# A change to a kernel

A Trainium2 kernel in raw Bass. Each change is traced through the code before it is run; then its result is given, and at the end why.

## The inputs

From the reference program:

~~~python
kernel_name = 'mk_lm_tower_d1_tok_ids768_r4_01feb7'
~~~

The reference program's inputs, by name, type and shape:

~~~text
x: int32 [8, 1024]
L0_tok_weight: float32 [50257, 192]
L0_attn_Wq: float32 [192, 192]
L0_attn_Wk: float32 [192, 192]
L0_attn_Wv: float32 [192, 192]
L0_attn_Wo: float32 [192, 192]
L0_ffn_W1_w: float32 [192, 576]
L0_ffn_W1_b: float32 [576]
L0_ffn_W2_w: float32 [192, 192]
L0_ffn_W2_b: float32 [192]
L0_ffn_r_w: float32 [192, 8]
L0_ffn_r_b: float32 [8]
L0_ffn_fc_w: float32 [8, 192, 768]
L0_ffn_fc_b: float32 [8, 768]
L0_ffn_proj_w: float32 [8, 768, 192]
L0_ffn_proj_b: float32 [8, 192]
L0_ffn_ln1_w: float32 [192]
L0_ffn_ln1_b: float32 [192]
L0_ffn_ln2_w: float32 [192]
L0_ffn_ln2_b: float32 [192]
~~~

## The kernel

This version passes the check below. Parts that the changes do not touch are left out, as marked.

~~~python
import concourse.bass as bass
from concourse import mybir
from contextlib import ExitStack
B, N, D = 8, 1024, 192
HEADS, DH = 12, 16
P = 128
GROUP = 4
G = HEADS // GROUP
TT = N // P
HALF = 512
NH = N // HALF
KD = 96
KT = D // KD
# ... lines 14 to 22 left out
LOWEST = -3.0e38
LN_EPS, GLOBAL_EPS = 1e-5, 1e-12
SCORE_SCALE, CHANNEL_SCALE = DH ** -0.5, N ** -0.5
# ... lines 26 to 32 stand in the diff
def key_tiles(half):
    return range(4 * (half + 1))
def diagonal(half, kt):
    return kt // 4 == half
def first_column(half, kt):
    return max(0, P * kt - HALF * half)
def max_tiles(half):
    return [(t, h, c) for t in range(4 * half, 4 * half + 4) for h in range(GROUP) for c in range(t // 4 + 1)]
class Order:
    BANKED = {"QK": "prep", "V": "prep", "XT": "prep", "SHIFT": "side", "SUMS": "side", "NORM": "side", "OUT": "side"}
    def __init__(self):
        self.jobs, self.count = [], {}
    def add(self, kind, **what):
        self.jobs.append((kind, what | {"before": dict(self.count)}))
        self.tally(kind)
        if kind in self.BANKED:
            self.tally(self.BANKED[kind])
    def tally(self, kind):
        self.count[kind] = self.count.get(kind, 0) + 1
def max_jobs(o, g, half, ahead):
    for t, h, c in max_tiles(half):
        yield lambda t=t, h=h, c=c: o.add("MAX", g=g, t=t, h=h, c=c, ahead=ahead)
    yield lambda: o.add("NEGATE", g=g, half=half)
def step(o, g, maxi, prep, next_ln, outs):
    for half in range(NH):
# ... lines 58 to 79 left out
        kts = list(key_tiles(half))
        maxima = list(max_jobs(o, maxi, half, 1)) if maxi is not None else []
        every, slots = len(maxima), GROUP * len(kts)
        for i in range(len(kts) + 1):
            if i < len(kts):
                for h in range(GROUP):
                    o.add("SCORE", g=g, half=half, kt=kts[i], h=h)
                    while every - len(maxima) < (GROUP * i + h + 1) * every // slots:
                        maxima.pop(0)()
                    while side and side[0][0] == GROUP * i + h:
# ... lines 90 to 95 stand in the diff
                    o.tally("DIAGONAL")
        assert not side
        o.add("EVAC", g=g, half=half)
    o.tally("UNIT")
def tail_order():
    o = Order()
    o.add("SUMS", g=G - 1, half=1)
    o.add("NORM", g=G - 1, half=1)
# ... lines 104 to 132 left out
    for half in range(NH):
# ... lines 134 to 137 left out
def batch_order(first, last):
    o = Order()
    units = list(range(G)) + [None if last else g for g in range(G - 1)]
    for g in range(G):
        step(o, units[g], units[g + 1], units[g + 2], g == 0 and not last, g == 0 and not first)
# ... lines 143 to 174 stand in the diff
    for order, times in parts:
        out.append((times if times > 1 else None, first, order, dict(start)))
        first += times
        for kind, n in order.count.items():
            start[kind] = start.get(kind, 0) + n * times
    return out
class Numbers:
    def __init__(self, start, per, loop, eng=None):
        self.start, self.per, self.loop, self.eng, self.held = start, per, loop, eng, {}
    def __call__(self, kind, what, each=1, more=0):
        fixed = each * (self.start.get(kind, 0) + what["before"].get(kind, 0)) + more
        per = each * self.per.get(kind, 0)
        if not per or isinstance(self.loop, int):
            return fixed
# ... lines 189 to 204 stand in the diff
    nc.disable_value_cache = True
    HEAD = head_order()
# ... lines 207 to 214 stand in the diff
            return whole.enter_context(nc.sbuf_tensor(name, shape, dt))
        hid = keep("hid", [P, B * TT, D], f32)
        ident = keep("ident", [P, P], f32)
        minus_half = keep("minus_half", [P, TT], f32)
        stat = keep("stat", [P, TT, nc.vector.BN_STATS_DIM], f32)
        mean_var = keep("mean_var", [P, TT, 2], f32)
# ... lines 221 to 226 stand in the diff
                        work(order, Numbers(start, order.count, b, eng), b + first if first else b)
                else:
                    work(order, Numbers(start, {}, 0), first)
        def wait(eng, sem, value):
            if not isinstance(value, int) or value > 0:
                eng.wait_ge(sem, value)
        attn = ExitStack()
        with attn:
            def sb(name, shape, dt):
                return attn.enter_context(nc.sbuf_tensor(name, shape, dt))
            def pb(name, shape, dt=f32):
                return attn.enter_context(nc.psum_tensor(name, shape, dt))
            def sem(name):
                return attn.enter_context(nc.semaphore(name))
            ids = sb("ids", [P, B * TT], i32)
# ... lines 242 to 244 left out
            xT = sb("xT", [KD, KT, N], f32)
# ... lines 246 to 268 left out
            ids_in = sem("ids_in")
            weights_in = sem("weights_in")
            gathered = [sem(f"gathered{b}") for b in range(B)]
            landed = sem("landed")
            const_pool = sem("const_pool")
            const_dve = sem("const_dve")
            stats_done = sem("stats_done")
            rstd_done = sem("rstd_done")
# ... lines 277 to 298 left out
            passed = {eng: sem(f"passed_{name}") for name, eng in
                      (("vector", nc.vector), ("gpsimd", nc.gpsimd))}
            def run(eng, work):
                run_stretches(eng, work, HEAD, STRETCHES)
            def apart(eng):
                eng.sem_inc(passed[eng], 1)
# ... lines 305 to 307 left out
            def _(sp):
                sp.dma_start(ids[:, :], tok).then_inc(ids_in, 16)
                for dst, src in ((wqk_sb, wqk), (wv_sb, wv), (wo_sb, wo)):
                    sp.dma_start(dst[:], src).then_inc(weights_in, 16)
                sp.wait_ge(const_dve, 4)
                def work(order, before, b):
                    for kind, w in order.jobs:
                        if kind == "STACK":
                            sp.wait_ge(part3_done, before("QK", w))
                            for s in range(SLOTS):
                                for dst, which, row in ((qs, Q_PARTS[s], 0), (ks, K_PARTS[s], P // 2)):
                                    sp.dma_start(dst[DH * s:DH * (s + 1), w["g"], :, :],
                                                 part[which][row:row + P // 2, :]).then_inc(stacked, 16)
                        if kind == "SHIFT":
                            sp.wait_ge(side_drained, before("side", w, 1, 2))
                            for r in range(SHIFT):
                                sp.dma_start(qs[STACK + r:STACK + r + 1, w["g"], :, half_of(w)],
                                             shift_row[GROUP * r:GROUP * (r + 1), :]).then_inc(shifted, 16)
# ... lines 326 to 331 stand in the diff
                pool.memset(mask[:, :], 0.0).then_inc(const_pool, 1)
                pool.memset(minus_half[:, :], -0.5).then_inc(const_pool, 1)
# ... lines 334 to 336 left out
                                       pattern=[[-1, P]], channel_multiplier=1).then_inc(const_pool, 1)
                pool.affine_select(out=pick[:, :], in_=pick[:, :], compare_op=ALU.not_equal, fill=1.0, base=-DH,
# ... lines 339 to 355 stand in the diff
                            pool.wait_ge(stats_done, before("LN", w, 2 * TT, 2 * TT))
                            apart(pool)
                            pool.tensor_scalar(rstd[:, :], mean_var[:, :, 1], LN_EPS, None, ALU.add).then_inc(rstd_done, 1)
                            pool.wait_ge(rstd_done, before("LN", w, 2, 1))
                            pool.tensor_tensor(rstd[:, :], rstd[:, :], minus_half[:, :], ALU.pow).then_inc(rstd_done, 1)
                        if kind == "QK":
                            c = half_of(w)
                            pool.wait_ge(prep_drained, before("prep", w, 1, 2))
                            apart(pool)
                            pool.tensor_copy(part[1][:, c], rest[:, w["half"], :]).then_inc(part2_done, 1)
                            pool.wait_ge(part2_done, before("QK", w, 1, 1))
                            pool.tensor_tensor(part[2][:, c], rest[:, w["half"], :], part[1][:, c], ALU.subtract).then_inc(part3_done, 1)
                        if kind == "SUMS":
                            pool.wait_ge(side_drained, before("side", w, 1, 2))
                            apart(pool)
# ... lines 371 to 373 left out
                        if kind == "SCORE" and diagonal(w["half"], w["kt"]) and w["h"] == GROUP - 1:
                            pool.wait_ge(exp_done, before("SCORE", w, 1, 3))
                            c = first_column(w["half"], w["kt"])
                            tile = prob[:, w["before"].get("BLOCK", 0) % PROBS, :, c:c + P]
# ... lines 378 to 384 stand in the diff
                act.sem_inc(o_evacuated, 1)
                act.wait_ge(weights_in, 16 * 3)
                act.wait_ge(const_dve, 4)
                def work(order, before, b):
                    for kind, w in late(order.jobs, ("XT", "QK", "SHIFT", "EVAC"), 2):
                        if kind == "XT":
                            act.wait_ge(prep_filled, before("prep", w, 1, 1))
                            act.activation(xT[:, w["k"], half_of(w)], prep_ps[0:KD, :], ACT.Copy).then_inc(prep_drained, 1)
                        if kind == "QK":
                            wait(act, stacked, before("STACK", w, STACK_DMAS))
                            act.wait_ge(prep_filled, before("prep", w, 1, 1))
                            act.activation(part[0][:, half_of(w)], prep_ps[:, :], ACT.Copy).then_inc(part1_done, 1)
                        if kind == "SHIFT":
                            wait(act, shifted, before("SHIFT", w, SHIFT_DMAS))
                            act.wait_ge(side_filled, before("side", w, 1, 1))
                            act.activation(shift_row[:, :], side_ps16[0:SHIFT * GROUP, 0:HALF], ACT.Copy).then_inc(side_drained, 1)
                        if kind == "SCORE":
                            c = first_column(w["half"], w["kt"])
                            if w["h"] == 0:
                                act.wait_ge(value_done, before("BLOCK", w, 1, 1))
                            act.wait_ge(score_filled, before("SCORE", w, 1, 1))
                            act.activation(prob[:, w["before"].get("BLOCK", 0) % PROBS, w["h"], c:HALF],
                                           score_ps[:, w["before"].get("SCORE", 0) % 2, c:HALF],
                                           ACT.Exp, scale=SCORE_SCALE).then_inc(exp_done, 1)
                        if kind == "EVAC":
                            act.wait_ge(side_drained, before("side", w, 1, 1))
                            act.wait_ge(value_done, before("VALUE", w, 1, PROBS))
                            act.activation(on[:, w["g"], half_of(w)], o_ps[:, :], ACT.Copy).then_inc(o_evacuated, 1)
                run(act, work)
            @block.vector
            def _(dve):
                dve.memset(v[:, :, :, :, DH:VW], 1.0).then_inc(const_dve, 1)
                dve.memset(ks[STACK:STACK + SHIFT, :, :, :], 1.0).then_inc(const_dve, 1)
                dve.memset(o_ps[:, :], 0.0).then_inc(const_dve, 1)
                dve.memset(maxima[:, :, :, :], LOWEST).then_inc(const_dve, 1)
                dve.sem_inc(max_drained, MAX_BANKS)
                dve.sem_inc(side_drained, 1)
                dve.sem_inc(prep_drained, 1)
                dve.wait_ge(const_dve, 4)
                dve.wait_ge(const_pool, 9)
                dve.wait_ge(weights_in, 16 * 3)
                def row(x, i):
                    return x[:, bass.ds(i, 1), :].rearrange("p a d -> p (a d)")
                def work(order, before, b):
                    for kind, w in late(order.jobs, ("QK", "V", "SUMS", "NORM", "OUT"), 2):
                        if kind == "LN":
                            nb = 0 if order is HEAD else b + 1
                            dve.wait_ge(landed, nb + 1)
                            for t in range(TT):
                                dve.bn_stats(stat[:, t, :], row(hid, TT * nb + t)).then_inc(stats_done, 1)
                            dve.wait_ge(stats_done, before("LN", w, 2 * TT, TT))
                            apart(dve)
                            for t in range(TT):
                                dve.bn_aggr(mean_var[:, t, :], stat[:, t, :]).then_inc(stats_done, 1)
                            dve.wait_ge(rstd_done, before("LN", w, 2, 2))
# ... lines 440 to 445 left out
                            dve.tensor_tensor(rest[:, w["half"], :], prep_ps[:, :], part[0][:, half_of(w)],
                                              ALU.subtract).then_inc(prep_drained, 1)
# ... lines 448 to 481 left out
                        if kind == "OUT":
                            dve.wait_ge(side_filled, before("side", w, 1, 1))
                            rows = hid[:, bass.ds(TT * (b - w["late"]) + 2 * w["pair"], 2), :]
# ... lines 485 to 488 left out
            def _(pe):
                pe.sem_inc(value_done, PROBS)
                pe.wait_ge(const_pool, 9)
                pe.wait_ge(const_dve, 4)
# ... lines 493 to 495 left out
                def work(order, before, b):
                    for kind, w in order.jobs:
                        if kind in ("XT", "QK", "V"):
                            if kind == "XT" and w["k"] == 0 and w["half"] == 0:
                                pe.wait_ge(ln_done, before("LN", w, TT))
# ... lines 501 to 576 left out
        nrm = keep("nrm", [P, B * TT, D], f32)
        row_stats = keep("row_stats", [P, B * TT, nc.vector.BN_STATS_DIM], f32)
        channel = ExitStack()
        with channel:
            def sb(name, shape, dt=f32):
                return channel.enter_context(nc.sbuf_tensor(name, shape, dt))
            def pb(name, shape):
                return channel.enter_context(nc.psum_tensor(name, shape, f32))
            def sem(name):
                return channel.enter_context(nc.semaphore(name))
# ... lines 587 to 595 stand in the diff
            s_masked = sb("s_masked", [KD, KT, KD])
            s_top = sb("s_top", [KD, KT])
            s_low = sb("s_low", [KD, KT, KD])
            s_exp = sb("s_exp", [KD, KT, KD])
            s_sum = sb("s_sum", [KD, KT])
# ... lines 601 to 608 stand in the diff
            rows_ps = pb("rows_ps", [P, 2, HALF])
            out_ps = pb("out_ps", [P, 2, HALF])
            weights_in = sem("weights2_in")
            const_pool = sem("const2_pool")
            const_dve = sem("const2_dve")
            stats_done = sem("stats2a_done")
            rstd_done = sem("rstd2_done")
            ln_done = sem("ln2_done")
            kept = sem("kept")
            turned = sem("turned")
            turned_out = sem("turned_out")
            gram_filled = sem("gram_filled")
            gram_out = sem("gram_out")
            chain_filled = sem("chain_filled")
            chain_out = sem("chain_out")
            low_done = sem("low_done")
# ... lines 625 to 631 stand in the diff
            passed = {eng: sem(f"passed2_{name}") for name, eng in (("vector", nc.vector), ("gpsimd", nc.gpsimd))}
            block = channel.enter_context(nc.Block())
            def apart(eng):
# ... lines 635 to 642 stand in the diff
                    sp.dma_start(dst[:, :, :], src).then_inc(weights_in, 16)
            @block.gpsimd
            def _(pool):
# ... lines 646 to 650 left out
                pool.wait_ge(const_pool, 2)
                pool.affine_select(out=heads, in_=heads, compare_op=ALU.is_ge, fill=NEG, base=DH - 1,
# ... lines 653 to 679 stand in the diff
                            act.activation(gram[0:TALL[w["i"]], w["i"], :], gram_ps[0:TALL[w["i"]], 0:D + 1],
                                           ACT.Copy).then_inc(gram_out, 1)
                        if kind == "SCORES":
                            act.wait_ge(low_done, before("SCORES", w, 1, 1))
# ... lines 684 to 718 stand in the diff
                            for k in range(KT):
                                ins = dve.tensor_copy(mixed[0:TALL[k], k, :], chain_ps[0:TALL[k], D * k:D * (k + 1)])
                            ins.then_inc(chain_out, 1)
                        if kind == "SCORES":
                            dve.wait_ge(chain_filled, before("SCORES", w, 4, 2))
                            s_ps = chain_ps[0:KD, 0:D].rearrange("p (m e) -> p m e", m=KT)
                            dve.tensor_tensor(s_masked[:, :, :], s_ps, blocks[:, :, :], ALU.add).then_inc(chain_out, 1)
                            dve.wait_ge(chain_out, before("SCORES", w, 4, 3))
                            dve.tensor_reduce(s_top[:, :], s_masked[:, :, :], AX.X, ALU.max).then_inc(soft, 1)
                            dve.wait_ge(soft, before("SCORES", w, 4, 1))
                            dve.tensor_tensor(s_low[:, :, :], s_masked[:, :, :], s_top[:, :].unsqueeze(2).to_broadcast([KD, KT, KD]),
                                              ALU.subtract).then_inc(low_done, 1)
                            dve.wait_ge(exp2_done, before("SCORES", w, 1, 1))
                            dve.tensor_reduce(s_sum[:, :], s_exp[:, :, :], AX.X, ALU.add).then_inc(soft, 1)
                            dve.wait_ge(soft, before("SCORES", w, 4, 2))
                            dve.reciprocal(s_inv[:, :], s_sum[:, :]).then_inc(soft, 1)
                            dve.wait_ge(soft, before("SCORES", w, 4, 3))
                            dve.tensor_tensor(attend[:, :, :], s_exp[:, :, :], s_inv[:, :].unsqueeze(2).to_broadcast([KD, KT, KD]),
                                              ALU.mult).then_inc(soft, 1)
                        if kind == "TURN":
                            dve.wait_ge(chain_filled, before("TURN", w, 4, 3))
                            dve.tensor_copy(attendT[:, :, :], chain_ps[0:KD, 0:D].rearrange("p (m c) -> p m c", m=KT)).then_inc(chain_out, 1)
# ... lines 741 to 760 stand in the diff
            def _(pe):
                pe.wait_ge(weights_in, 16 * 4)
                pe.wait_ge(const_dve, 3)
                def transpose(out, in_, one):
                    return pe.matmul(out, in_, one, is_transpose=True, start=True, stop=True)
                def tile(k):
                    return slice(KD * k, KD * k + TALL[k])
                def work(order, before, b):
                    for kind, w in order.jobs:
                        if kind == "GRAM":
                            if w["i"] == 0:
                                pe.wait_ge(ln_done, before("GRAM", w, TT // 2, TT))
                            pe.wait_ge(gram_out, before("GRAM", w, 1, 1))
# ... lines 774 to 777 left out
                        if kind == "XT":
                            pe.wait_ge(turned_out, before("XT", w, 1, 1))
# ... lines 780 to 783 left out
                        if kind == "MIX":
                            pe.wait_ge(gram_out, before("MIX", w, KT, KT + 1))
                            pe.wait_ge(chain_out, before("MIX", w, 4, 1))
# ... lines 787 to 791 left out
                        if kind == "SCORES":
                            pe.wait_ge(chain_out, before("SCORES", w, 4, 2))
# ... lines 794 to 798 left out
                        if kind == "TURN":
                            pe.wait_ge(soft, before("TURN", w, 4, 4))
                            pe.wait_ge(chain_out, before("TURN", w, 4, 3))
                            for m in range(KT):
                                ins = transpose(chain_ps[0:KD, KD * m:KD * (m + 1)], attend[:, m, :], ident[0:KD, 0:KD])
                            ins.then_inc(chain_filled, 1)
                        if kind == "UNITE":
                            pe.wait_ge(chain_out, before("UNITE", w, 4, 4))
                            for k in range(KT):
                                for m in range(KT):
                                    ins = pe.matmul(chain_ps[0:TALL[k], D * k + KD * m:D * k + KD * (m + 1)],
# ... lines 810 to 836 stand in the diff
        with moe:
            def sb(name, shape, dt=f32):
                return moe.enter_context(nc.sbuf_tensor(name, shape, dt))
            def pb(name, shape):
                return moe.enter_context(nc.psum_tensor(name, shape, f32))
            def sem(name):
                return moe.enter_context(nc.semaphore(name))
            ROWS = B * TT
# ... lines 845 to 927 left out
            def _(sp):
# ... lines 929 to 937 left out
                def load(batch, parity):
                    for c in range(TOP):
                        e = sp.value_load(which_row[0:1, bass.ds(batch.times(TOP, c), 1)], min_val=0, max_val=E - 1)
                        sp.dma_start(fc[:, parity, c, :, :], fc_w[bass.ds(e, 1), :, :].rearrange("a (k p) f -> p (a k) f", p=KD)).then_inc(weights_in[parity], 16)
# ... lines 942 to 944 left out
                def work(batch, more):
                    if more:
                        sp.wait_ge(bias_done, batch.times(1, 1))
                        sp.sem_inc(passed, 1)
                        nxt = Batch(batch.pair, 1) if batch.odd == 0 else Batch(batch.pair + 1, 0)
                        load(nxt, 1 - batch.odd)
# ... lines 951 to 957 left out
            def _(pool):
# ... lines 959 to 968 left out
                def work(batch, more):
                    pool.wait_ge(x1_done, batch.times(1, 1))
                    pool.wait_ge(bias_done, batch.times(1, 1))
                    pool.tensor_tensor(nrm[:, bass.ds(batch.times(TT), TT), :], x1[:, batch.odd, :, :],
                                       pj_bias[:, batch.odd, :].unsqueeze(1).to_broadcast([P, TT, D]), ALU.add).then_inc(x1_kept, 1)
                    pool.wait_ge(stats2_done, batch.times(TT, TT))
                    rows = nrm[:, bass.ds(batch.times(TT), TT), :]
                    pool.tensor_tensor(rows, rows, ln_b[:, 2, :].unsqueeze(1).to_broadcast([P, TT, D]), ALU.mult).then_inc(finished, 1)
                    rows = hid[:, bass.ds(batch.times(TT), TT), :]
                    pool.tensor_tensor(rows, rows, ln_b[:, 3, :].unsqueeze(1).to_broadcast([P, TT, D]), ALU.add).then_inc(finished, 1)
# ... lines 979 to 983 left out
                for b in range(B):
                    pool.wait_ge(final_1, b + 1)
                    rows = nrm[:, TT * b:TT * (b + 1), :]
                    pool.tensor_tensor(rows, rows, c_b[:, :].unsqueeze(1).to_broadcast([P, TT, D]), ALU.add).then_inc(final_2, 1)
            @block.scalar
            def _(act):
# ... lines 990 to 999 left out
                def work(batch, more):
                    act.wait_ge(weights_in[batch.odd], batch.pair * LOADS + LOADS)
                    for half in range(NH):
                        for i in range(HT):
                            act.wait_ge(fc_filled, batch.times(NH * HT, HT * half + i + 1))
                            act.activation(act_h[:, i, :], fc_ps[:, i % 4, :], ACT.Gelu_apprx_tanh,
                                           bias=fcb[:, batch.odd, i // FT, i % FT:i % FT + 1]).then_inc(gelu_done, 1)
                    if more:
                        turn(batch.times(4, 4))
                turn(0)
                by_batch(act, work)
            count = [0]
            @block.vector
            def _(dve):
# ... lines 1014 to 1053 left out
                def work(batch, more):
# ... lines 1055 to 1065 left out
                    for half in range(NH):
                        for pair in range(2):
# ... lines 1068 to 1071 left out
                            rows = nrm[:, bass.ds(batch.times(TT, 2 * i), 2), :]
# ... lines 1073 to 1091 left out
                dve.wait_ge(stats2_done, ROWS)
# ... lines 1093 to 1097 left out
                for b in range(B):
                    rows = slice(TT * b, TT * (b + 1))
# ... lines 1100 to 1102 left out
            def _(pe):
# ... lines 1104 to 1112 left out
                def averages(norm, moments_at):
                    pe.wait_ge(small, moments_at)
                    pe.matmul(xt_ps[:, norm, 0:2], average[:, :], moments[:, norm, :], start=True, stop=True).then_inc(small_pe, 1)
                    pe.wait_ge(small, moments_at + 3)
                    pe.matmul(xt_ps[:, norm, 4:5], average[:, :], spread[:, norm, 1:2], start=True, stop=True).then_inc(small_pe, 1)
# ... lines 1118 to 1128 left out
                def turn(parity, x1_at, first):
                    pe.wait_ge(x1_done, x1_at)
                    for k in range(KT):
                        for half in range(NH):
                            pe.wait_ge(xt_drained, first + (NH * k + half + 1))
# ... lines 1134 to 1137 left out
                def work(batch, more):
                    p = batch.odd
                    pe.wait_ge(weights_in[p], batch.pair * LOADS + LOADS)
                    for half in range(NH):
                        if half == 0:
                            pe.wait_ge(xt_drained, batch.times(4, 6))
                        for i in range(HT):
                            pe.wait_ge(gelu_done, batch.times(NH * HT, HT * half + i + 1))
                            for k in range(KT):
                                ins = pe.matmul(fc_ps[:, i % 4, :], fc[:, p, i // FT, k, P * (i % FT):P * (i % FT + 1)],
                                                x1T[:, k, HALF * half:HALF * (half + 1)], start=k == 0, stop=k == KT - 1)
                            ins.then_inc(fc_filled, 1)
                        if half == NH - 1 and more:
                            turn(1 - p, batch.times(1, 2), batch.times(4, 4))
                        pe.wait_ge(scaled, batch.times(TOP, TOP))
                        pe.wait_ge(gelu_done, batch.times(NH * HT, HT * (half + 1) + 4))
                        for pair in range(2):
                            pe.wait_ge(z_drained, batch.times(4, 2 * half + pair + 1))
                            for t in range(2):
                                c = 2 * pair + t
                                for i in range(HT):
                                    ins = pe.matmul(z_ps[:, pair, D * t:D * (t + 1)], act_h[:, i, P * c:P * (c + 1)],
                                                    pj[:, p, i // FT, i % FT, :], start=i == 0, stop=i == HT - 1)
                            ins.then_inc(z_filled, 1)
# ... lines 1162 to 1166 left out
def layout(given):
    import numpy as np
    out = {}
    ids = np.asarray(given["x"])
# ... lines 1171 to 1179 left out
    for h in range(GROUP):
        out["wo"][32 * h:32 * h + DH] = o.reshape(G, GROUP, DH, D)[:, h].transpose(1, 0, 2)
    def tall(w, b):
        rows = np.zeros((KD + 1, KT, w.shape[1]), w.dtype)
        rows[:KD] = w.reshape(KT, KD, -1).transpose(1, 0, 2)
        rows[KD, 1] = b
        return rows
    w1, b1 = np.asarray(given["L0_ffn_W1_w"]), np.asarray(given["L0_ffn_W1_b"])
# ... lines 1188 to 1194 stand in the diff
    norms = [np.asarray(given["L0_ffn_" + n]) for n in ("ln1_w", "ln1_b", "ln2_w", "ln2_b")]
    out["ln"] = np.stack(norms)
    out["ln_cols"] = np.ascontiguousarray(np.stack(norms[:2]).reshape(2, KT, KD).transpose(2, 0, 1))
    return out
def kernel(**inputs):
    import numpy as np
# ... lines 1201 to 1205 left out
    for name in INPUTS:
        a = np.ascontiguousarray(laid[name])
        arrays[f"in_{name}"] = a
        args.append(nc.dram_tensor(f"in_{name}", a.shape, mybir.dt.from_np(a.dtype), kind="ExternalInput").ap())
    args.append(nc.dram_tensor("out_rows", (B, N, D), mybir.dt.float32, kind="ExternalOutput").ap())
# ... lines 1211 to 1213 left out
~~~

## The check

Each version is built for the chip and then run in the instruction-level simulator with its race detector on. The run must end, and the outputs must be finite and agree with the reference within bounds. A version can fail by a data race, a semaphore race, a deadlock, NaN or inf, wrong values, a read of memory that it has not written, or a refusal by the build. The simulator fills memory that was never written with NaN and refuses most reads of bytes that still belong to an earlier tile.

## Change 1, to the kernel above

~~~diff
--- before.py
+++ after.py
@@ -26,7 +26,7 @@
 Q_PARTS = (0, 0, 1, 1, 0, 2)
 K_PARTS = (0, 1, 0, 1, 2, 0)
 TALL = (KD, KD + 1)
-RUN = KD
+THIRD = D // 3
 MOMENTS, VARIANCE = 1, 6
 YSUM, XMEAN, NEGTOP, CHOSEN, GATES = 13, 15, 17, 21, 22
 MOMENTS_2, VARIANCE_2, ADDEND = 23, 28, 31
@@ -90,6 +90,8 @@
                         _, kind, what = side.pop(0)
                         o.add(kind, **what)
                 o.tally("BLOCK")
+                if diagonal(half, kts[i]):
+                    o.tally("DIAGONAL_SCORES")
             if i > 0:
                 o.add("VALUE", g=g, half=half, kt=kts[i - 1], last=i == len(kts))
                 if diagonal(half, kts[i - 1]):
@@ -143,32 +145,40 @@
     return o
 def channel_head():
     o = Order()
-    o.add("LN")
+    o.add("STAT", u=0)
+    o.add("LN", u=0)
     for i in range(KT):
         o.add("GRAM", i=i)
     for i in range(4):
-        o.add("XT", k=i // NH, half=i % NH)
-    o.add("LN")
+        o.add("XT", k=i // NH, half=i % NH, u=0)
+    o.add("STAT", u=1)
+    o.add("LN", u=1)
     return o
-def channel_order(gram, norm):
+def channel_pair(last):
     o = Order()
-    o.add("MIX")
-    if gram:
-        o.add("GRAM", i=0)
-    o.add("SCORES")
-    if gram:
-        o.add("GRAM", i=1)
-    o.add("TURN")
-    o.add("UNITE")
-    for i in range(4):
-        o.add("ROWS", a=i // 2, half=i % 2)
-    if gram:
+    for u in range(2):
+        gram, norm = not (last and u), not last
+        o.add("MIX", u=u)
+        if norm:
+            o.add("STAT", u=u + 2)
+        if gram:
+            o.add("GRAM", i=0)
+        o.add("SCORES", u=u)
+        if gram:
+            o.add("GRAM", i=1)
+            o.add("XT", k=0, half=0, u=1 - u)
+        o.add("TURN", u=u)
+        if gram:
+            o.add("XT", k=0, half=1, u=1 - u)
+        o.add("UNITE", u=u)
         for i in range(4):
-            o.add("XT", k=i // NH, half=i % NH)
-    for i in range(4):
-        o.add("OUT", pair=i)
-    if norm:
-        o.add("LN")
+            if gram and i < NH:
+                o.add("XT", k=1, half=i, u=1 - u)
+            o.add("ROWS", n=i, u=u)
+        for i in range(4):
+            o.add("OUT", pair=i, u=u)
+            if norm and i == 1:
+                o.add("LN", u=u + 2)
     return o
 def stretches(head, parts):
     out, start, first = [], dict(head.count), 0
@@ -189,16 +199,12 @@
         if per not in self.held:
             self.held[per] = self.eng.snap(self.loop * per)
         return self.held[per] + fixed
-def pieces(flat):
-    out, at = [], 0
-    while at < RUN:
-        r, token = divmod(flat + at, N)
-        count = min(RUN - at, N - token)
-        if at % 64 and count > 32:
-            count = 32
-        out.append((at, count, r, token))
-        at += count
-    return out
+def rows_of(n):
+    for i in range(2):
+        for upper in range(2):
+            for r in range(3):
+                s, third = divmod(N // 64 * r + 2 * (2 * n + i) + upper, 3)
+                yield 64 * upper, i, r, third, s
 def build(nc, tok, table, wqk, wv, wo, wk2, wq2, wvT2, w2, r_w, r_b, fc_w, fc_b, pj_w, pj_b, ln, ln_cols, out):
     f32, bf16, i32, u32 = mybir.dt.float32, mybir.dt.bfloat16, mybir.dt.int32, mybir.dt.uint32
     ALU, ACT, AX = mybir.AluOpType, mybir.ActivationFunctionType, mybir.AxisListType
@@ -207,8 +213,7 @@
     STRETCHES = stretches(HEAD, [(batch_order(True, False), 1), (batch_order(False, False), B - 2),
                                  (batch_order(False, True), 1), (tail_order(), 1)])
     HEAD_2 = channel_head()
-    STRETCHES_2 = stretches(HEAD_2, [(channel_order(True, True), B - 2), (channel_order(True, False), 1),
-                                     (channel_order(False, False), 1)])
+    STRETCHES_2 = stretches(HEAD_2, [(channel_pair(False), B // 2 - 1), (channel_pair(True), 1)])
     whole = ExitStack()
     with whole:
         def keep(name, shape, dt):
@@ -221,6 +226,8 @@
         rstd = keep("rstd", [P, TT], f32)
         def run_stretches(eng, work, head, parts):
             work(head, Numbers({}, {}, 0), 0)
+            run_batches(eng, work, parts)
+        def run_batches(eng, work, parts):
             for batches, first, order, start in parts:
                 if batches:
                     with eng.Fori(0, batches) as b:
@@ -326,6 +333,18 @@
                 run(sp, work)
             @block.gpsimd
             def _(pool):
+                def gather(tiles):
+                    for i in tiles:
+                        pool.indirect_dma_start(
+                            out=hid[:, i, :], out_offset=None, in_=table,
+                            in_offset=bass.IndirectOffsetOnAxis(ap=ids[:, i:i + 1].bitcast(u32), axis=0)
+                        ).then_inc(gathered[i // TT], 16)
+                def land(batches):
+                    for b in batches:
+                        pool.wait_ge(gathered[b], 16 * TT)
+                        pool.sem_inc(landed, 1)
+                pool.wait_ge(ids_in, 16)
+                gather(range(TT))
                 pool.memset(ident[:, :], 0.0).then_inc(const_pool, 1)
                 pool.memset(identb[:, :], 0.0).then_inc(const_pool, 1)
                 pool.memset(pick[:, :], 0.0).then_inc(const_pool, 1)
@@ -339,17 +358,6 @@
                                    pattern=[[-32, GROUP]], channel_multiplier=1).then_inc(const_pool, 1)
                 pool.affine_select(out=mask[:, HALF - P:HALF], in_=mask[:, HALF - P:HALF], compare_op=ALU.is_ge,
                                    fill=NEG, base=0, pattern=[[-1, P]], channel_multiplier=1).then_inc(const_pool, 1)
-                pool.wait_ge(ids_in, 16)
-                for b in range(B):
-                    for t in range(TT):
-                        i = TT * b + t
-                        pool.indirect_dma_start(
-                            out=hid[:, i, :], out_offset=None, in_=table,
-                            in_offset=bass.IndirectOffsetOnAxis(ap=ids[:, i:i + 1].bitcast(u32), axis=0)
-                        ).then_inc(gathered[b], 16)
-                for b in range(B):
-                    pool.wait_ge(gathered[b], 16 * TT)
-                    pool.sem_inc(landed, 1)
                 def work(order, before, b):
                     for kind, w in order.jobs:
                         if kind == "LN":
@@ -378,7 +386,17 @@
                             apart(pool)
                             pool.affine_select(out=tile, in_=tile, compare_op=ALU.is_ge, fill=0.0, base=0,
                                                pattern=[[0, GROUP], [1, P]], channel_multiplier=-1).then_inc(masked, 1)
-                run(pool, work)
+                            if order is STRETCHES[0][2]:
+                                each = (B - 2) * TT // (G * TT)
+                                at = 2 * TT + each * w["before"].get("DIAGONAL_SCORES", 0)
+                                gather(range(at, at + each))
+                    if order is STRETCHES[0][2]:
+                        land(range(2, B))
+                land([0])
+                work(HEAD, Numbers({}, {}, 0), 0)
+                gather(range(TT, 2 * TT))
+                land([1])
+                run_batches(pool, work, STRETCHES)
             @block.scalar
             def _(act):
                 act.sem_inc(exp_done, 2)
@@ -587,9 +605,9 @@
             wq_sb = sb("wq2_sb", [KD + 1, KT, D])
             wk_sb = sb("wk2_sb", [KD + 1, KT, D])
             wvT_sb = sb("wvT2_sb", [KD, KT, D + 1])
-            w2_sb = sb("w2_sb", [KD + 1, KT, D])
+            w2_sb = sb("w2_sb", [P, 2, D])
             x = sb("x_rows", [P, TT, D + 1])
-            xT = sb("xT2", [KD + 1, KT, N])
+            xT = sb("xT2", [KD + 1, 2, KT, N])
             gram = sb("gram", [KD + 1, KT, D + 1])
             mixed = sb("mixed", [KD + 1, KT, D])
             blocks = sb("blocks", [KD, KT, KD])
@@ -601,8 +619,8 @@
             s_inv = sb("s_inv", [KD, KT])
             attend = sb("attend", [KD, KT, KD])
             attendT = sb("attendT", [KD, KT, KD])
-            united = sb("united", [KD + 1, KT, 3, 64])
-            rowsT = sb("rowsT", [KD + 1, KT, 64, 16])
+            united = sb("united", [KD + 1, KT, D])
+            rowsT = sb("rowsT", [P, 2, 64, 16])
             xt_ps = pb("xt2_ps", [P, 2, HALF])
             gram_ps = pb("gram_ps", [P, HALF])
             chain_ps = pb("chain_ps", [P, HALF])
@@ -625,7 +643,8 @@
             exp2_done = sem("exp2_done")
             soft = sem("soft")
             rows_filled = sem("rows_filled")
-            rows_out = sem("rows_out")
+            rows_out_act = sem("rows_out_act")
+            rows_out_dve = sem("rows_out_dve")
             out_filled = sem("out_filled")
             out_out = sem("out_out")
             out_stats = sem("out_stats")
@@ -635,8 +654,13 @@
                 eng.sem_inc(passed[eng], 1)
             def run(eng, work):
                 run_stretches(eng, work, HEAD_2, STRETCHES_2)
-            def norm_batch(order, before, b, w):
-                return (1 if w["before"].get("LN", 0) else 0) if order is HEAD_2 else b + 2
+            def tiles(b, w, t=0):
+                return b * (2 * TT) + (TT * w["u"] + t)
+            def outputs_of(w, first, i, r):
+                return rows_ps[first:first + THIRD, w["n"] % 2, D * i:D * (i + 1)].rearrange("p (q r) -> p r q", r=3)[:, r, :]
+            def third_of(third):
+                first = THIRD * (third % 2)
+                return rowsT[first:first + THIRD, third // 2, :, :]
             @block.sync
             def _(sp):
                 for dst, src in ((wq_sb, wq2), (wk_sb, wk2), (wvT_sb, wvT2), (w2_sb, w2)):
@@ -653,27 +677,27 @@
                                    pattern=[[0, KT], [DH, KD // DH], [0, DH]], channel_multiplier=-1).then_inc(const_pool, 1)
                 def work(order, before, b):
                     for kind, w in order.jobs:
-                        if kind == "LN":
-                            pool.wait_ge(stats_done, before("LN", w, 2 * TT, 2 * TT))
+                        if kind == "STAT":
+                            pool.wait_ge(stats_done, before("STAT", w, 2 * TT, 2 * TT))
                             apart(pool)
                             pool.tensor_scalar(rstd[:, :], mean_var[:, :, 1], LN_EPS, None, ALU.add).then_inc(rstd_done, 1)
-                            pool.wait_ge(rstd_done, before("LN", w, 2, 1))
+                            pool.wait_ge(rstd_done, before("STAT", w, 2, 1))
                             pool.tensor_tensor(rstd[:, :], rstd[:, :], minus_half[:, :], ALU.pow).then_inc(rstd_done, 1)
+                        if kind == "LN":
                             pool.wait_ge(ln_done, before("LN", w, TT, TT))
                             apart(pool)
-                            pool.tensor_copy(nrm[:, bass.ds(TT * norm_batch(order, before, b, w), TT), :],
-                                             x[:, :, 0:D]).then_inc(kept, 1)
+                            pool.tensor_copy(nrm[:, bass.ds(tiles(b, w), TT), :], x[:, :, 0:D]).then_inc(kept, 1)
                 run(pool, work)
             @block.scalar
             def _(act):
                 act.sem_inc(turned_out, 2)
                 act.sem_inc(gram_out, 1)
-                act.sem_inc(rows_out, 2)
+                act.sem_inc(rows_out_act, 2)
                 def work(order, before, b):
                     for kind, w in order.jobs:
                         if kind == "XT":
                             act.wait_ge(turned, before("XT", w, 1, 1))
-                            act.activation(xT[0:KD, w["k"], HALF * w["half"]:HALF * (w["half"] + 1)],
+                            act.activation(xT[0:KD, w["u"], w["k"], HALF * w["half"]:HALF * (w["half"] + 1)],
                                            xt_ps[0:KD, w["half"], :], ACT.Copy).then_inc(turned_out, 1)
                         if kind == "GRAM":
                             act.wait_ge(gram_filled, before("GRAM", w, 1, 1))
@@ -684,35 +708,37 @@
                             act.activation(s_exp[:, :, :], s_low[:, :, :], ACT.Exp, scale=CHANNEL_SCALE).then_inc(exp2_done, 1)
                         if kind == "ROWS":
                             act.wait_ge(rows_filled, before("ROWS", w, 1, 1))
-                            act.activation(rowsT[0:KD, w["a"], :, 8 * w["half"]:8 * (w["half"] + 1)].rearrange("p q s -> p s q"),
-                                           rows_ps[0:KD, w["half"], :].rearrange("p (s q) -> p s q", q=64),
-                                           ACT.Copy).then_inc(rows_out, 1)
+                            for first, i, r, third, srow in rows_of(w["n"]):
+                                if first:
+                                    ins = act.activation(third_of(third)[:, :, srow], outputs_of(w, first, i, r), ACT.Copy)
+                            ins.then_inc(rows_out_act, 1)
                 run(act, work)
             @block.vector
             def _(dve):
                 dve.memset(x[:, :, D:D + 1], 1.0).then_inc(const_dve, 1)
-                dve.memset(xT[KD:KD + 1, :, :], 1.0).then_inc(const_dve, 1)
-                dve.memset(rowsT[KD:KD + 1, :, :, :], 1.0).then_inc(const_dve, 1)
+                dve.memset(xT[KD:KD + 1, :, :, :], 1.0).then_inc(const_dve, 1)
+                dve.memset(rowsT[THIRD:THIRD + 1, 1, :, :], 1.0).then_inc(const_dve, 1)
                 dve.sem_inc(chain_out, 1)
                 dve.sem_inc(out_out, 2)
+                dve.sem_inc(rows_out_dve, 2)
                 dve.wait_ge(const_pool, 3)
                 def row(t, i):
                     return t[:, bass.ds(i, 1), :].rearrange("p a d -> p (a d)")
                 def work(order, before, b):
                     for kind, w in order.jobs:
-                        if kind == "LN":
-                            nb = norm_batch(order, before, b, w)
+                        if kind == "STAT":
                             for t in range(TT):
-                                dve.bn_stats(stat[:, t, :], row(hid, TT * nb + t)).then_inc(stats_done, 1)
-                            dve.wait_ge(stats_done, before("LN", w, 2 * TT, TT))
+                                dve.bn_stats(stat[:, t, :], row(hid, tiles(b, w, t))).then_inc(stats_done, 1)
+                            dve.wait_ge(stats_done, before("STAT", w, 2 * TT, TT))
                             apart(dve)
                             for t in range(TT):
                                 dve.bn_aggr(mean_var[:, t, :], stat[:, t, :]).then_inc(stats_done, 1)
+                        if kind == "LN":
                             wait(dve, turned, before("XT", w))
                             wait(dve, kept, before("LN", w))
                             dve.wait_ge(rstd_done, before("LN", w, 2, 2))
                             for t in range(TT):
-                                dve.tensor_scalar(x[:, t, 0:D], row(hid, TT * nb + t), mean_var[:, t, 0:1],
+                                dve.tensor_scalar(x[:, t, 0:D], row(hid, tiles(b, w, t)), mean_var[:, t, 0:1],
                                                   rstd[:, t:t + 1], ALU.subtract, ALU.mult).then_inc(ln_done, 1)
                         if kind == "MIX":
                             dve.wait_ge(chain_filled, before("MIX", w, 4, 1))
@@ -741,20 +767,26 @@
                         if kind == "UNITE":
                             dve.wait_ge(chain_filled, before("UNITE", w, 4, 4))
                             for k in range(KT):
-                                ins = dve.tensor_copy(united[0:TALL[k], k, :, :],
-                                                      chain_ps[0:TALL[k], D * k:D * (k + 1)].rearrange("p (q r) -> p r q", r=3))
+                                ins = dve.tensor_copy(united[0:TALL[k], k, :], chain_ps[0:TALL[k], D * k:D * (k + 1)])
                             ins.then_inc(chain_out, 1)
+                        if kind == "ROWS":
+                            dve.wait_ge(rows_filled, before("ROWS", w, 1, 1))
+                            apart(dve)
+                            for first, i, r, third, srow in rows_of(w["n"]):
+                                if not first:
+                                    ins = dve.tensor_copy(third_of(third)[:, :, srow], outputs_of(w, first, i, r))
+                            ins.then_inc(rows_out_dve, 1)
                         if kind == "OUT":
                             if w["pair"] == 0:
                                 dve.wait_ge(kept, before("MIX", w))
                             dve.wait_ge(out_filled, before("OUT", w, 1, 1))
-                            rows = nrm[:, bass.ds(TT * b + 2 * w["pair"], 2), :]
+                            rows = nrm[:, bass.ds(tiles(b, w, 2 * w["pair"]), 2), :]
                             dve.tensor_tensor(rows, out_ps[:, w["pair"] % 2, 0:2 * D].rearrange("p (t d) -> p t d", d=D), rows,
                                               ALU.add).then_inc(out_out, 1)
                             dve.wait_ge(out_out, before("OUT", w, 1, 3))
                             for t in range(2):
-                                dve.bn_stats(row(row_stats, TT * b + 2 * w["pair"] + t),
-                                             row(nrm, TT * b + 2 * w["pair"] + t)).then_inc(out_stats, 1)
+                                dve.bn_stats(row(row_stats, tiles(b, w, 2 * w["pair"] + t)),
+                                             row(nrm, tiles(b, w, 2 * w["pair"] + t))).then_inc(out_stats, 1)
                 run(dve, work)
                 dve.wait_ge(out_stats, B * TT)
             @block.tensor
@@ -810,27 +842,27 @@
                                                     wvT_sb[:, m, tile(k)], attendT[:, m, :], start=True, stop=True)
                             ins.then_inc(chain_filled, 1)
                         if kind == "ROWS":
-                            if w["a"] == 0 and w["half"] == 0:
+                            if w["n"] == 0:
                                 pe.wait_ge(chain_out, before("UNITE", w, 4, 1))
-                                pe.wait_ge(turned_out, before("XT", w, 1, 2))
-                            pe.wait_ge(rows_out, before("ROWS", w, 1, 1))
-                            for s in range(8 * w["half"], 8 * (w["half"] + 1)):
-                                q0 = 64 * (s - 8 * w["half"])
-                                for first, count, r, token in pieces(D * s + RUN * w["a"]):
-                                    for k in range(KT):
-                                        ins = pe.matmul(rows_ps[first:first + count, w["half"], q0:q0 + 64],
-                                                        xT[0:TALL[k], k, token:token + count],
-                                                        united[0:TALL[k], k, r, :], start=k == 0, stop=k == KT - 1)
+                                pe.wait_ge(turned_out, before("UNITE", w, 4, 2))
+                            pe.wait_ge(rows_out_act, before("ROWS", w, 1, 1))
+                            pe.wait_ge(rows_out_dve, before("ROWS", w, 1, 1))
+                            for i in range(2):
+                                first = P * (2 * w["n"] + i)
+                                for k in range(KT):
+                                    ins = pe.matmul(rows_ps[:, w["n"] % 2, D * i:D * (i + 1)], xT[0:TALL[k], w["u"], k, first:first + P],
+                                                    united[0:TALL[k], k, :], start=k == 0, stop=k == KT - 1)
                             ins.then_inc(rows_filled, 1)
                         if kind == "OUT":
                             if w["pair"] == 0:
-                                pe.wait_ge(rows_out, before("ROWS", w, 1, 2))
+                                pe.wait_ge(rows_out_act, before("ROWS", w, 1, 2))
+                                pe.wait_ge(rows_out_dve, before("ROWS", w, 1, 2))
                             pe.wait_ge(out_out, before("OUT", w, 1, 1))
                             for t in range(2):
-                                for a in range(KT):
-                                    cols = rowsT[0:TALL[a], a, 8 * (2 * w["pair"] + t):8 * (2 * w["pair"] + t + 1), :]
+                                for a, depth in ((0, P), (1, THIRD + 1)):
+                                    cols = rowsT[0:depth, a, 8 * (2 * w["pair"] + t):8 * (2 * w["pair"] + t + 1), :]
                                     ins = pe.matmul(out_ps[:, w["pair"] % 2, D * t:D * (t + 1)], cols.rearrange("p q s -> p (q s)"),
-                                                    w2_sb[0:TALL[a], a, :], start=a == 0, stop=a == KT - 1)
+                                                    w2_sb[0:depth, a, :], start=a == 0, stop=a == KT - 1)
                             ins.then_inc(out_filled, 1)
                 run(pe, work)
         moe = ExitStack()
@@ -1188,7 +1220,9 @@
     out["wq2"] = tall(w1[:, :D], b1[:D])
     out["wk2"] = tall(w1[:, D:2 * D], b1[D:2 * D])
     out["wvT2"] = np.ascontiguousarray(np.concatenate([w1[:, 2 * D:], b1[None, 2 * D:]]).T.reshape(KT, KD, D + 1).transpose(1, 0, 2))
-    out["w2"] = tall(np.asarray(given["L0_ffn_W2_w"]), np.asarray(given["L0_ffn_W2_b"]))
+    w, b = np.asarray(given["L0_ffn_W2_w"]), np.asarray(given["L0_ffn_W2_b"])
+    out["w2"] = np.zeros((P, 2, D), w.dtype)
+    out["w2"][:, 0], out["w2"][:THIRD, 1], out["w2"][THIRD, 1] = w[:P], w[P:], b
     for name, key in (("r_w", "r_w"), ("r_b", "r_b"), ("fc_w", "fc_w"), ("fc_b", "fc_b"), ("pj_w", "proj_w"), ("pj_b", "proj_b")):
         out[name] = np.asarray(given["L0_ffn_" + key])
     out["fc_b"] = np.ascontiguousarray(out["fc_b"].reshape(E, FT, P).transpose(0, 2, 1))
~~~

### Trace

1. Inventory, in diff order.
 - Constants: `RUN` goes, `THIRD` = 64 arrives.
 - `step` tallies `DIAGONAL_SCORES`.
 - `channel_head` and `channel_pair` split LN into STAT and LN, add a unit `u`, and move the XT jobs earlier.
 - `pieces` becomes `rows_of`. `STRETCHES_2` becomes 3 looped pairs plus a last pair. `run_batches` is split off.
 - Pool (attention): `gather`/`land` spread the indirect DMAs into `hid`; semaphores `gathered`, `landed`, `ids_in`.
 - Channel buffers: `w2_sb` [128,2,192], `xT` with two slots, `united` [97,2,192], `rowsT` [128,2,64,16].
 - `rows_out` becomes `rows_out_act` and `rows_out_dve`. ACT and DVE share the ROWS drain; PE ROWS and OUT take new shapes. `layout` packs `w2` again.

2. Gather coverage. `each` = 6·8 // (3·8) = 2. A step has 4 diagonal key tiles in half 0 (kt 0..3) and 4 in half 1 (kt 4..7), so 8 per g and 24 per batch order. The tally comes after the four h of a tile, so at h = 3 the count is 0, 1, …, 23. `at` therefore runs 16, 18, …, 62, and tiles 16..63 are each gathered once. Tiles 0..7 go before the constants, 8..15 after HEAD. All 64 are covered, with 8 DMAs per `gathered[b]`, as `16 * TT` expects. The first stretch has `times` 1, so all indices are Python ints, and `STRETCHES[0][2]` is the order in the tuple `(…, first, order, …)`.

3. Does a reader precede a landing? DVE waits `landed, nb + 1`. HEAD needs 1: `land([0])` stands before `work(HEAD…)`. Stretch 0 has nb = 1 and needs 2: `land([1])` stands before `run_batches`. Stretch 1 starts at b = 1 and needs 3: `land(range(2, B))` closes stretch 0 on Pool and waits only for DMAs. Could Pool and DVE block each other in HEAD? Pool LN needs `stats_done`, DVE needs only `landed` 1, already given. No cycle. The moved `pool.wait_ge(ids_in, 16)` still precedes the first read of `ids`, and SP issues that load first. In-flight rows 16..63 do not meet batch 0 rows that DVE touches in stretch 0.

4. The `rows_of` map. The wanted flat index is 3072q + 192s + j with channel 3q + r and token t, so 1024r + t = 192s + j. In blocks of 64: 16r + t//64 = 3s + j//64. The code has `divmod(N // 64 * r + 2 * (2 * n + i) + upper, 3)`, where 2(2n+i)+upper is the token block of PE tile `P * (2n + i)`. First trip n=0, i=0, upper 0, r=0: block 0, s 0, third 0. Middle n=1, i=1, upper 1, r=1: 16+7 = 23, s 7, third 2. Last n=3, i=1, upper 1, r=2: 32+15 = 47, s 15, third 2. The 48 blocks are distinct, so every cell of 16 s by 3 thirds is written before OUT.

5. Where the thirds land. Third 0: partitions 0..63 of plane 0. Third 1: 64..127 of plane 0. Third 2: 0..63 of plane 1. `w2[:,0]` = w[:128], `w2[:64,1]` = w[128:], row 64 of plane 1 is the bias. The ones come from `rowsT[THIRD:THIRD + 1, 1, :, :]`, and no third writes that partition of plane 1. OUT reads depths 128 and 65, so nothing unwritten is read. `cols` spans q groups of 8 by 16 s, token 16q+s.

6. ROWS on PE: stationary `xT[0:TALL[k], u, k, 128 tokens]`, moving `united[…, k, :]` of 192, output [128,192] at column 0 or 192 of one bank, 384 of 512 floats. Does `start` of i=1 hurt i=0? The Trainium skill's PSUM page says `first_mm` clears bits over the bank and keeps the data; group i=0 is finished by then.

7. Two engines drain one bank at once. ACT takes `first` = 64, DVE `first` = 0, so ACT reads partitions 64..127 and DVE 0..63 of bank n%2. The PSUM page measures a collision only per bank × 32-partition quadrant; different quadrants of one bank ran clean. Here the quadrants are {2,3} against {0,1}, so the reads may overlap. Their `rowsT` writes may share partitions but never the same (plane, s). Copies from partitions 64.. to 0.. and the reverse keep 64 lanes at starts 0 or 64; output and input shapes are both [64,64].

8. Bank reuse. Both semaphores begin at 2. PE at ROWS index R waits R+1 on each, hence R−1 drains, which includes index R−2, the bank's last user. The increment sits on the last of six copies per engine; the PSUM page calls the ScalarE and VectorE queues strict FIFO. OUT pair 0 of unit 0: ROWS before = 4, waits 6, all four drains. The next unit's overwrite of `rowsT` follows `rows_filled`, which PE issues after the earlier OUT matmuls; matmuls complete in program order.

9. `xT` slots. Head XT fills slot 0. Unit 0 reads slot 0 and turns batch 1 into slot 1; unit 1 the reverse. ROWS waits `turned_out` ≥ 4·UNITE + 2: at unit 0, 4+2 = 6 = initial 2 plus head's 4; at unit 1, 10 = 2+8, batch 1's four. Unit 7: 34 = 2+32. The slot being filled was last read by the previous unit's ROWS, earlier on PE than the `turned` increment. Both ones rows are set by `xT[KD:KD + 1, :, :, :]`.

10. Units and tails. `tiles` = 16b + 8u + t. Loop b=0, u=2: batch 2; b=2, u=3: 32+24 = 56, batch 7, ending at 64, in bounds. The last pair gets b = 3: 48 and 56. With `last`, u=0 still does GRAM/XT for batch 7 and u=1 does none.

11. STAT/LN counts. LN index L needs `rstd_done` 2L+2, and STAT L is done by alternation. Unit 0's STAT(2) rewrites `mean_var`; is an old reader alive? DVE's LN(1) waited for Pool's `rstd`, and the DVE reads precede the new `bn_stats`, whose `stats_done` DVE waits for before `bn_aggr`; Pool rewrites `rstd` only after the new `stats_done`. LN(2) overwrites `x` after `turned` ≥ 8 and `kept` ≥ 2, so GRAM, XT and the nrm copy of batch 1 are through. GRAM waits 4·GRAM+8: unit 0 16, unit 1 24, matching LN(1), LN(2).

12. Deadlock walk, unit 0. PE: MIX, GRAM, SCORES, GRAM, XT, TURN, XT, UNITE, XT, ROWS, XT, three ROWS, OUT. ACT has the same relative order. DVE: MIX, STAT, SCORES, TURN, UNITE, ROWS, OUT0, OUT1, LN, OUT2, OUT3. PE OUT3 needs only DVE's OUT1; LN(2) needs nothing from PE beyond `turned`. `kept` ≥ MIX at OUT is batch m's copy, two units old. Nothing circular. The bodies of GRAM, XT and MIX on PE are left out.

13. Space: `xT` grows by 8 KiB beside `hid` and `nrm` of 48 KiB each; far from the limit. The PSUM declarations stand unchanged.

14. Forecast: no fault was met. The riskiest new access is the joint ACT/DVE read of `rows_ps` with its write into `rowsT`; `if first:` against `if not first:` parts it by quadrant, and PE's paired waits on `rows_out_act` and `rows_out_dve` close the reuse. A pass is expected.

Verdict before the run: it passes the check (chance of passing: 88 in 100).

### Result

The version passed the check.

## Why change 1 passed

A near version deadlocked:

~~~text
DeadlockException: Deadlock detected!
simulate(): machine quiescent with 11 timeline(s) still parked — deadlock:
  Core 0: PE waits for ACT, ACT waits for PE.
  The program has branches, so an instruction said to be still to come may never run.
  Core 0: PE is stuck at I-17068 (FusedRegOps, just before kernel.py:853): turned_out (Sem144) is 9 and must be >= 10. ACT I-10595 (Activation, kernel.py:700) adds 1 on each pass of its loop, and ACT is stuck in that loop at I-10613; 11 more instructions would add to it.
[cut]
~~~

From that version to this one:

~~~diff
--- before.py
+++ after.py
@@ -845,5 +845,5 @@
                             if w["n"] == 0:
                                 pe.wait_ge(chain_out, before("UNITE", w, 4, 1))
-                                pe.wait_ge(turned_out, before("UNITE", w, 4, 6))
+                                pe.wait_ge(turned_out, before("UNITE", w, 4, 2))
                             pe.wait_ge(rows_out_act, before("ROWS", w, 1, 1))
                             pe.wait_ge(rows_out_dve, before("ROWS", w, 1, 1))
~~~

The change spreads the next batch's four XT jobs through the unit: two come before UNITE, `k=1, half=0` before ROWS 0, and `k=1, half=1` only after it. The easiest place to break is PE's wait at `w["n"] == 0`, now `before("UNITE", w, 4, 2)`.

In unit 0, UNITE is 1 there, so PE needs 6: ACT's initial 2 plus the head's four turns. Those four filled the slot that ROWS reads. At unit 1 it needs 10, which adds batch 1's four. Each unit thus waits for its own batch, all turned one unit earlier.

The near version asked for 4·1 + 6 = 10. By ROWS 0 only three new turns precede it on PE, so the count can reach 2 + 4 + 3 = 9. That is the message's "9 and must be >= 10". The fourth turn stands behind the stuck wait on PE. ACT reaches ROWS 0 after the third turn and likely parks on `rows_filled`; the message does not name that wait.

The deciding rule comes from the code, and the message confirms it: a wait may count only increments that do not depend on work queued behind it on the same engine.

The trace in hindsight. The forecast was right. Step 9 decided it, with the 6 and 10 recounted correctly, and step 12's PE order puts the fourth XT after ROWS 0.

Step 7 is false in "never the same (plane, s)". Block 0 (DVE) is s 0, third 0 and block 1 (ACT) is s 0, third 1, both in plane 0. Partitions 0..63 and 64..127 keep them apart; what never repeats is (third, s).

Step 3 is false in "DVE needs only `landed` 1": DVE also waits for `rstd_done`, `const_pool` 9 and `weights_in`. No cycle follows.

Step 12 left PE's GRAM, XT and MIX bodies unseen, and step 13 formed no space total. The pass settles both for build and simulator, not for a chip run (not run).

To carry over. When jobs are interleaved so that the next unit's producers stand partly after a consumer on the same engine, count the increments that can exist at that consumer's wait, and check that its threshold covers only the data it reads.
